# Two transformer layers with cross-attention, rotary self-attention and feed-forward blocks

A Trainium2 kernel in raw Bass, and a series of changes to it. Each change is traced through the code, then its result is given.

The kernel first loads constants and runs a `prep` stream that splits weights into high and low parts and projects the context. It then handles two layers over eight batch entries, with the attention steps of entry `i + 1` placed beside the feed-forward steps of entry `i` inside `eng.Fori(0, B - 1)`. SP issues DMAs, PE does matmuls and transposes into eight PSUM banks, ACT and DVE empty the banks, and Pool handles parts of normalisation, rotary embedding and masking. Every engine walks the same step lists; `signals`, which reads `SIGNALS`, states how many increments each engine gives per step, and `Stream.after` turns these counts into the semaphore values that order readers behind writers. In `phases` each engine also waits for all counts of the preceding streams before it enters a layer.

## The inputs

The reference program's inputs, by name, type and shape:

~~~text
x: float32 [8, 512, 256]
ctx_1024: float32 [8, 64, 256]
L0_xattn_Wq: float32 [256, 256]
L0_xattn_bq: float32 [256]
L0_xattn_Wk: float32 [256, 256]
L0_xattn_bk: float32 [256]
L0_xattn_Wv: float32 [256, 256]
L0_xattn_bv: float32 [256]
L0_xattn_Wo: float32 [256, 256]
L0_xattn_bo: float32 [256]
L0_xattn_W1: float32 [256, 1024]
L0_xattn_b1: float32 [1024]
L0_xattn_W2: float32 [1024, 256]
L0_xattn_b2: float32 [256]
L1_xattn_ln1_g: float32 [256]
L1_xattn_ln1_b: float32 [256]
L1_xattn_sa_wq: float32 [256, 256]
L1_xattn_sa_bq: float32 [256]
L1_xattn_sa_wk: float32 [256, 256]
L1_xattn_sa_bk: float32 [256]
L1_xattn_sa_wv: float32 [256, 256]
L1_xattn_sa_bv: float32 [256]
L1_xattn_sa_wo: float32 [256, 256]
L1_xattn_sa_bo: float32 [256]
L1_xattn_ln2_g: float32 [256]
L1_xattn_ln2_b: float32 [256]
L1_xattn_ca_wq: float32 [256, 256]
L1_xattn_ca_bq: float32 [256]
L1_xattn_ca_wk: float32 [256, 256]
L1_xattn_ca_bk: float32 [256]
L1_xattn_ca_wv: float32 [256, 256]
L1_xattn_ca_bv: float32 [256]
L1_xattn_ca_wo: float32 [256, 256]
L1_xattn_ca_bo: float32 [256]
L1_xattn_ln3_g: float32 [256]
L1_xattn_ln3_b: float32 [256]
L1_xattn_fc1_w: float32 [256, 1024]
L1_xattn_fc1_b: float32 [1024]
L1_xattn_fc2_w: float32 [1024, 256]
L1_xattn_fc2_b: float32 [256]
~~~

## The kernel

This version passes the check below. Parts that the changes do not touch are left out, as marked.

~~~python
from contextlib import ExitStack
import concourse.bass as bass
import numpy as np
from concourse import mybir
F32 = mybir.dt.float32
F32R = mybir.dt.float32r
BF16 = mybir.dt.bfloat16
ACT = mybir.ActivationFunctionType
ALU = mybir.AluOpType
AX = mybir.AxisListType
P = 128
B = 8
T = 512
NT = T // P
D = 256
KT = D // P
H = 16
HD = D // H
S = 64
FF = 1024
FC = FF // P
PAIRS = H // 2
GROUPS = H // 4
VW = 32
PART = 3 * HD
EPS = 1e-5
SELF_BASE, SELF_MAX = (0, 64), (48, 112)
CROSS_BASE, CROSS_MAX = (0, 48), (96, 97)
CROSS_ROWS = 98
PEAK_BANKS = [[(0, 3, 0, 512)], [(0, 2, 0, 384), (0, 0, 384, 128)],
              [(1, 3, 0, 512)], [(1, 2, 0, 384), (1, 0, 384, 128)],
              [(0, 1, 0, 256), (1, 1, 256, 256)]]
SCORE_BANKS = [[(0, 0, 0, 512)], [(0, 1, 0, 384), (0, 3, 384, 128)],
               [(1, 0, 0, 512)], [(1, 1, 0, 384), (1, 3, 384, 128)],
               [(0, 2, 0, 256), (1, 2, 256, 256)]]
SIGNALS = {
# ... lines 37 to 44 left out
    "values": {"pe": 1, "dve": 1},
    "peak": {"pe": 1, "dve": 1},
    "cpeak": {"pe": 1, "dve": 1},
    "shift": {"pe": 1, "act": 1},
    "score": {"pe": 1, "act": 1, "pool": 1},
    "cscore": {"pe": 1, "act": 1},
    "weigh": {"pe": 1, "act": 1},
# ... lines 52 to 59 left out
    "fold": {"pe": 1, "dve": 2},
    "scale_bias": {"dve": 1},
    "cturn": {"pe": 1, "dve": 1},
    "ckeys": {"pe": 1, "act": 1, "dve": 1},
    "crows": {"pe": 1, "dve": 1},
    "crope": {"pool": 1, "dve": 2},
    "cflip": {"pe": 1, "act": 1, "dve": 1},
    "cvals": {"pe": 1, "dve": 1},
}
def signals(step):
    n = SIGNALS[step[0]]
    return {**n, "pe": 2} if step[0] in ("peak", "score") and step[2] == 4 else n
READER = {"turn": "dve", "dense": "dve", "heads": "dve", "values": "dve", "peak": "dve",
          "cpeak": "dve", "shift": "act", "score": "act", "cscore": "act", "tokens": "dve",
          "rows": "dve", "up": "act", "weigh": "act", "cweigh": "act",
          "fold": "dve", "cturn": "dve", "ckeys": "dve", "crows": "dve", "cflip": "dve",
          "cvals": "dve"}
ENGINES = ("pe", "act", "dve", "pool")
COST = {"turn": 4, "dense": 12, "heads": 12, "values": 12, "peak": 6, "cpeak": 3, "shift": 2,
        "score": 5, "cscore": 3, "weigh": 16, "cweigh": 8, "tokens": 4, "rows": 12,
        "up": 12, "down": 12}
class Stream:
    def __init__(self, ctx, nc, name, steps, ring, acc):
        self.steps = steps
        self.n = {e: 0 for e in ENGINES}
        self.first = {e: {} for e in ENGINES}
        self.bank, users = {}, {}
        self.before = {}
        order = []
        for step in steps:
            for e, k in signals(step).items():
                self.first[e][step] = self.n[e]
                self.n[e] += k
            if step[0] in ("weigh", "cweigh"):
                banks = (acc[0],)
            elif step[0] == "out":
                order.append((step, acc, True))
                continue
            elif step[0] == "down":
                if step[-1] == 0:
                    order.append((step, acc, False))
                continue
            elif step[0] in READER:
                banks = (ring[sum(len(o[1]) == 1 and o[1][0] in ring for o in order) % len(ring)],)
                self.bank[step] = banks[0]
            else:
                continue
            order.append((step, banks, True))
        for lap in range(2):
            for step, banks, _ in order:
                for b in banks:
                    if lap and step[0] != "out":
                        self.before[step] = users[b]
                    users[b] = (step, lap)
        self.sem = {e: ctx.enter_context(nc.semaphore(f"{name}_{e}_done")) for e in ENGINES}
    def after(self, b, engine, step, k=None):
        n = signals(step)[engine]
        k = n if k is None else k
        return b * self.n[engine] + (self.n[engine] + self.first[engine][step] + k)
    def bank_free(self, b, step):
        old, lap = self.before[step]
        who = "dve" if old[0] == "out" else READER[old[0]]
        value = self.after(b, who, old)
        return self.sem[who], value if lap else value - self.n[who]
    def start(self, engine, eng):
        eng.sem_inc(self.sem[engine], self.n[engine])
def self_steps():
    def peaks(pair):
        return [("peak", pair, s) for s in range(5)]
    def scores(pair):
        return [("score", pair, s) for s in range(5)]
    def beside(a, b):
        out = []
        for k in range(max(len(a), len(b))):
            out += a[k:k + 1] + b[k:k + 1]
        return out
# ... lines 136 to 151 left out
def leave_steps(tag):
    return ([("tokens", tag, i) for i in range(NT)] + [("turn", "a" + tag, g) for g in range(KT)]
            + [("rows", tag, r) for r in range(2)])
# ... lines 155 to 179 left out
def beside(ffn, att):
    total = [sum(COST.get(s[0], 0) for s in x) for x in (ffn, att)]
    at, done, out = [0, 0], [0, 0], []
    while at[0] < len(ffn) or at[1] < len(att):
        x = 0 if at[1] >= len(att) or (
            at[0] < len(ffn) and done[0] * total[1] <= done[1] * total[0]) else 1
        step = (ffn, att)[x][at[x]]
        out.append((x, step))
# ... lines 188 to 190 left out
WEIGHTS = [
# ... lines 192 to 195 left out
FOLDS = {"wq1": ("g1", "h1", 0.25, "bq1"), "wk1": ("g1", "h1", 1.0, "bk1"),
# ... lines 197 to 211 left out
ROWS = ["bo0", "b20", "bq1", "bk1", "bv1", "bo1", "bcq1", "bco1", "b21"]
CTX_ROWS = ["bv0", "bck1", "bcv1"]
CTX_W = ["ck0", "cv0", "ck1", "cv1"]
COLS = {"bq0": 0, "bk0": 2, "g1": 4, "h1": 6, "g2": 8, "h2": 10, "g3": 12, "h3": 14,
        "b10": 16, "b11": 24}
N_COLS = 32
def build(nc, d):
    with ExitStack() as ctx:
        def sb(name, shape, dt=F32, c=ctx):
            return c.enter_context(nc.sbuf_tensor(name, shape, dt))
        def hi_lo(name, shape, c=ctx):
            return [sb(f"{name}_{x}", shape, F32R, c) for x in ("hi", "lo")]
        def sem(name):
            return ctx.enter_context(nc.semaphore(name))
        bounce = {n: nc.dram_tensor(f"bounce_{n}", [2, D, T], F32, kind="Internal").ap()
                  for n in ("q0", "q", "k", "r")}
        ctx_keys = nc.dram_tensor("ctx_keys", [2, 2, D, B * S], F32, kind="Internal").ap()
        ctx_vals = nc.dram_tensor("ctx_vals", [2, P, B, PAIRS * VW], F32, kind="Internal").ap()
        x_mid = nc.dram_tensor("x_mid", [B, T, D], F32, kind="Internal").ap()
        ident = sb("ident", [P, P])
        ident_bf = sb("ident_bf", [P, P], BF16)
        mask2 = sb("mask2", [P, 2 * P], BF16)
        rope_cos = sb("rope_cos", [P, NT, 8])
        rope_sin = sb("rope_sin", [P, NT, 2, 8])
# ... lines 236 to 239 left out
        W = [{}, {}]
# ... lines 241 to 247 left out
        kstack = sb("kstack", [P, PAIRS, T], F32R)
        vself = sb("vself", [P, NT, H, VW])
        probs_b = sb("probs_b", [P, 8, T])
        with ExitStack() as c:
            stage = [sb(f"stage{i}", [P, FC * D], c=c) for i in range(3)]
            ctx_in = sb("ctx_in", [P, NT, D], c=c)
            ctx_t = sb("ctx_t", [P, KT, B * S], c=c)
            ctx_w = {n: sb(f"ctx_{n}", [P, KT, D], c=c) for n in CTX_W}
            ctx_rows = sb("ctx_rows", [P, len(CTX_ROWS), D], c=c)
            key_ones = sb("key_ones", [1, 2, PAIRS, 2 * S], c=c)
            ctx_cos = sb("ctx_cos", [P, 8], c=c)
            ctx_sin = sb("ctx_sin", [P, 2, 8], c=c)
            k_raw, k_sin, k_rot = (sb(n, [P, NT, D], c=c) for n in ("k_raw", "k_sin", "k_rot"))
            kdense = [hi_lo(f"kdense{x}", [P, KT, B * S], c) for x in range(2)]
            v_all = [sb(f"v_all{x}", [P, B, PAIRS, VW], c=c) for x in range(2)]
        qstack = sb("qstack", [P, PAIRS, T], F32R)
        turned = hi_lo("turned", [P, KT, T])
        fturned = hi_lo("fturned", [P, KT, T])
        x_in = sb("x_in", [P, NT, D])
# ... lines 267 to 289 left out
        bank = [ctx.enter_context(nc.psum_tensor(f"bank{i}", [P, 512], F32)) for i in range(8)]
        def prob(k):
            return probs_a[:, k, :] if k < 8 else probs_b[:, k - 8, :]
        def self_prob(pair, slot):
            return prob(pair % 3 * 5 + slot)
        def row(name):
            return rows_bc[:, ROWS.index(name), :]
        def col(name, k=0):
            return cols[:, COLS[name] + k:COLS[name] + k + 1]
# ... lines 299 to 302 left out
        order = [beside(ffn[x].steps, att[x].steps) for x in range(2)]
        consts_loaded = sem("consts_loaded")
        passed = sem("passed")
        ctx_loaded = sem("ctx_loaded")
        stage_loaded = [sem(f"stage_loaded{i}") for i in range(3)]
# ... lines 308 to 311 left out
        decoder_ready = sem("decoder_ready")
        x_loaded = [sem(f"x_loaded{x}") for x in range(2)]
        context_loaded = [sem(f"context_loaded{x}") for x in range(2)]
        bounced = {n: sem(f"bounced_{n}") for n in bounce}
        stacked = {n: sem(f"stacked_{n}") for n in bounce}
        max_loaded = [{("c", 0): sem("max_loaded0_c")},
                      {("c", 0): sem("max_loaded1_c"),
                       **{("s", g): sem(f"max_loaded_s{g}") for g in range(GROUPS)}}]
        stored = [sem(f"stored{x}") for x in range(2)]
        N_CONSTS = 9
        JOBS = [(layer, w) for layer in range(2) for w in WEIGHTS[layer]]
        def phases(eng, name, part, prepare, between):
            for s in streams:
                if s.n.get(name):
                    s.start(name, eng)
            prepare()
            for step in prep.steps:
                part(prep, 0, 0, step)
            for x in range(2):
                for s in ([prep], [att[0], ffn[0]])[x]:
                    for e in ENGINES:
                        if s.n[e]:
                            eng.wait_ge(s.sem[e], s.n[e] * (1 + (1 if s is prep else B)))
                between(x)
                for step in att[x].steps:
                    part(att[x], x, 0, step)
                with eng.Fori(0, B - 1) as i:
                    for ahead, step in order[x]:
                        part((ffn, att)[ahead][x], x, i + ahead, step)
                for step in ffn[x].steps:
                    part(ffn[x], x, B - 1, step)
        def apart(eng):
            eng.sem_inc(passed, 1)
        def gain_of(name, k):
            gain, _, factor, _ = FOLDS[name]
            return quarter[:, {"g1": 0, "g2": 2}[gain] + k:{"g1": 0, "g2": 2}[gain] + k + 1] \
                if factor != 1.0 else col(gain, k)
        def rope_parts(name, i):
            if name == "qk":
                return [(qk_raw[:, i % 2, :], qk_rot[:, i, :], qk_sin[:, i % 2, :], i)]
            return [(qk_raw[:, i % 2, n * D:(n + 1) * D], qk_rot[:, 2 * i + n, 0:D],
                     qk_sin[:, i % 2, n * D:(n + 1) * D], 2 * i + n) for n in range(2)]
        block = ctx.enter_context(nc.Block())
        @block.sync
        def _(sp):
            def prepare():
                sp.dma_start(ident[:], d["ident"]).then_inc(consts_loaded, 16)
                sp.dma_start(cols[:], d["cols"]).then_inc(consts_loaded, 16)
                sp.dma_start(rows_bc[:].rearrange("p a b -> p (a b)"),
                             d["rows"].to_broadcast([P, len(ROWS) * D])).then_inc(consts_loaded, 16)
                load_weight(0)
                sp.dma_start(ctx_in[:], d["ctx"].rearrange("(n p) d -> p n d", p=P))\
# ... lines 364 to 366 left out
                      .then_inc(ctx_loaded, 16)
                load_weight(1)
                load_weight(2)
                sp.dma_start(ctx_rows[:].rearrange("p a b -> p (a b)"),
                             d["ctx_rows"].to_broadcast([P, len(CTX_ROWS) * D]))\
                  .then_inc(ctx_loaded, 16)
                sp.dma_start(ctx_cos[:], d["ctx_cos"]).then_inc(consts_loaded, 16)
                sp.dma_start(ctx_sin[:].rearrange("p a b -> p (a b)"), d["ctx_sin"])\
                  .then_inc(consts_loaded, 16)
                sp.dma_start(ident_bf[:], d["ident_bf"]).then_inc(consts_loaded, 16)
                sp.dma_start(mask2[:], d["mask2"]).then_inc(consts_loaded, 16)
                sp.dma_start(rope_cos[:].rearrange("p a b -> p (a b)"), d["rope_cos"])\
                  .then_inc(consts_loaded, 16)
                sp.dma_start(rope_sin[:].rearrange("p a b c -> p (a b c)"), d["rope_sin"])\
                  .then_inc(consts_loaded, 16)
                sp.wait_ge(kctx_cleared, 4)
                for p in range(2):
                    sp.dma_start(kctx[CROSS_MAX[p]:CROSS_MAX[p] + 1, :, :].bitcast(F32),
                                 key_ones[0:1, p, :, :]).then_inc(kctx_ones, 16)
            def load_weight(j):
                layer, (w, name, kt, n) = JOBS[j]
                if j >= 3:
                    old = (JOBS[j - 3][0], JOBS[j - 3][1][0])
                    sp.wait_ge(prep.sem["dve"], prep.after(0, "dve", ("split_w", *old)))
                    if ("fold", old[1]) in prep.first["pe"] and old[0] == 1:
                        sp.wait_ge(prep.sem["pe"], prep.after(0, "pe", ("fold", old[1])))
                sp.dma_start(stage[j % 3][:, 0:kt * n].rearrange("p (k n) -> p k n", k=kt),
# ... lines 394 to 407 left out
            def stack(s, x, b, name):
                key = "q0" if x == 0 else name
                last = ("dense", "q", 1) if x == 0 else ("turn", name, 1)
                dense = turned if name == "k" else qdense
                sp.wait_ge(s.sem["dve"], s.after(b, "dve", last))
                for h in range(2):
                    sp.dma_start(bounce[key][h].rearrange("(g p) n -> p g n", p=P),
                                 dense[h][:].bitcast(F32)).then_inc(bounced[key], 16)
                sp.wait_ge(bounced[key], b * 32 + 32)
                into = kstack if name == "k" else qstack
                start = SELF_BASE if x and name in "qk" else CROSS_BASE
                parts = (0, 0, 1) if name == "k" else (0, 1, 0)
                for p in range(2):
                    for n, h in enumerate(parts):
                        src = bounce[key][h].rearrange("(t two e) n -> two e t n", two=2, e=HD)
                        at = start[p] + n * HD
                        sp.dma_start(into[at:at + HD, :, :].bitcast(F32), src[p])\
                          .then_inc(stacked[key], 16)
            def part(s, x, b, step):
                kind = step[0]
                if kind == "split_w":
                    j = [(a, w[0]) for a, w in JOBS].index(step[1:]) + 3
                    if j < len(JOBS):
                        load_weight(j)
                elif kind == "fetch":
                    last = ("turn", "x", 1) if x == 0 else ("turn", "y", 1)
                    sp.wait_ge(s.sem["pe"], s.after(b, "pe", last) - s.n["pe"])
                    apart(sp)
                    sp.wait_ge(s.sem["pool"], s.after(b, "pool", ("base", "c")) - s.n["pool"])
                    apart(sp)
                    src = (d["x"], x_mid)[x][b]
                    sp.dma_start(x_in[:], src.rearrange("(n p) d -> p n d", p=P))\
                      .then_inc(x_loaded[x], 16)
                elif kind == "context":
                    sp.wait_ge(s.sem["pe"],
                               s.after(b, "pe", ("cweigh", GROUPS - 1)) - s.n["pe"])
                    apart(sp)
                    for p in range(2):
                        for n, h in enumerate((0, 0, 1)):
                            src = ctx_keys[x, h].rearrange("(t two e) (b s) -> two b e t s",
                                                           two=2, e=HD, s=S)
                            at = CROSS_BASE[p] + n * HD
                            sp.dma_start(kctx[at:at + HD, :, S * p:S * p + S].bitcast(F32),
                                         src[p, b]).then_inc(context_loaded[x], 16)
                    sp.dma_start(vctx[:].rearrange("p t c -> p (t c)"), ctx_vals[x, :, b, :])\
                      .then_inc(context_loaded[x], 16)
                elif kind == "stack":
                    stack(s, x, b, step[1])
                elif kind == "maxrow":
                    _, tag, g = step
                    loaded = max_loaded[x][tag, g]
                    sp.wait_ge(s.sem["act"], s.after(b, "act", ("shift", tag, g)))
                    heads, first, at = (4, 2 * g, SELF_MAX) if tag == "s" else (H, 0, CROSS_MAX)
                    for p in range(2):
                        sp.dma_start(qstack[at[p]:at[p] + 1, first:first + heads // 2, :]
                                     .bitcast(F32),
                                     max_row[p:heads:2, g % 2, :].bitcast(F32))\
                          .then_inc(loaded, 16)
                elif kind == "out":
                    sp.wait_ge(s.sem["dve"], s.after(b, "dve", step))
                    apart(sp)
                    dst = (x_mid, d["out"])[x][b]
                    sp.dma_start(dst.rearrange("(n p) d -> p n d", p=P), fbase[:])\
                      .then_inc(stored[x], 16)
            for x in range(2):
                sp.sem_inc(stored[x], 16)
            phases(sp, "sp", part, prepare, between)
            sp.wait_ge(stored[1], 16 * (B + 1))
        @block.tensor
        def _(pe):
            def mm(out, stationary, moving, start, stop, at=None, **kw):
                if at is not None:
                    kw["tile_position"] = at
                return nc.tensor.matmul(out, stationary, moving, start=start, stop=stop, **kw)
# ... lines 482 to 486 left out
            def tile(t, i, k, a, n=P):
                return t[i][:, k, a:a + n]
            def transposes(s, x, b, step):
                name, g = step[1:]
                if name == "x" and x == 0:
                    pe.wait_ge(x_loaded[0], b * 16 + 16)
                    src = x_in
                elif name == "f" and x == 0:
                    a = att[0]
                    pe.wait_ge(a.sem["dve"], a.after(b, "dve", ("rows", "c", 1)))
# ... lines 497 to 516 left out
            def part(s, x, b, step):
# ... lines 518 to 550 left out
                elif kind == "peak":
# ... lines 552 to 555 left out
                    for n, (p, i, at, n_keys) in enumerate(PEAK_BANKS[slot]):
                        rows_ = slice(SELF_BASE[p], SELF_BASE[p] + PART)
                        if slot == 4 and n == 1:
                            last.then_inc(s.sem["pe"], 1)
                            pe.wait_ge(s.sem["pe"], s.after(b, "pe", step, 1))
# ... lines 561 to 563 left out
                    if slot in (0, 2):
                        last = mm(out[:, 3 * P:], ident_bf[:], mask2[:, 0:P], False, True)
                    elif slot in (1, 3):
                        last = mm(out[:, 2 * P:], ident_bf[:], mask2[:], False, True)
                    else:
                        last = mm(out[:].rearrange("p (a q) -> p a q", a=2)[:, :, P:],
                                  ident_bf[:], mask2[:].rearrange("p (a q) -> p a q", a=2),
                                  False, True)
                elif kind == "cpeak":
# ... lines 573 to 583 left out
                elif kind == "shift":
                    _, tag, g = step
                    made = ("peak", 2 * g + 1, 4) if tag == "s" else ("cpeak", NT - 1, 1)
                    pe.wait_ge(s.sem["dve"], s.after(b, "dve", made))
                    n = 4 if tag == "s" else H
                    for i in range(NT):
                        last = nc.tensor.transpose(out[0:n, i * P:(i + 1) * P],
                                                   neg_max[:, i, n * g:n * g + n], ident[:])
                elif kind == "score":
                    _, pair, slot = step
                    if pair % 2 == 0 and slot == 0:
                        pe.wait_ge(max_loaded[x]["s", pair // 2], b * 32 + 32)
                    for n, (p, i, at, n_q) in enumerate(SCORE_BANKS[slot]):
                        rows_ = slice(SELF_BASE[p], SELF_BASE[p] + PART + 1)
                        if slot == 4 and n == 1:
                            last.then_inc(s.sem["pe"], 1)
                            pe.wait_ge(s.sem["pe"], s.after(b, "pe", step, 1))
# ... lines 601 to 609 left out
                elif kind == "weigh":
                    g = step[1]
                    pe.wait_ge(s.sem["pool"], s.after(b, "pool", ("score", 2 * g + 1, 4)))
                    if g == 0:
                        pe.wait_ge(s.sem["dve"], s.after(b, "dve", ("values", 1)))
# ... lines 615 to 617 left out
                            slot = next(k for k in range(5) for e in SCORE_BANKS[k]
                                        if e[:2] == (p, i))
                            at, n_q = next(e[2:] for e in SCORE_BANKS[slot] if e[:2] == (p, i))
                            last = mm(out[32 * j:32 * j + VW, i * P:], vself[:, i, 4 * g + j, :],
                                      self_prob(pair, slot)[:, at:at + n_q],
                                      i == 0, i == NT - 1, (0, 32 * j))
                elif kind == "cweigh":
                    g = step[1]
                    pe.wait_ge(s.sem["act"], s.after(b, "act", ("cscore", 2 * g + 1)))
                    apart(pe)
                    for j in range(4):
                        t, p = 2 * g + j // 2, j % 2
                        last = mm(out[32 * j:32 * j + VW, :], vctx[S * p:S * p + S, t, :],
                                  prob(t)[S * p:S * p + S, :], True, True, (S * p, 32 * j))
                elif kind == "tokens":
                    _, tag, i = step
                    pe.wait_ge(s.sem["act"], s.after(
                        b, "act", ("weigh" if tag == "s" else "cweigh", GROUPS - 1)))
                    for g in range(GROUPS):
                        last = nc.tensor.transpose(out[:, g * P:(g + 1) * P],
                                                   out_t[:, g, i * P:(i + 1) * P], ident[:])
                elif kind == "up":
                    c = step[1]
# ... lines 641 to 643 left out
                elif kind == "down":
# ... lines 645 to 650 left out
                    for i in range(NT):
                        for n, (h, w) in enumerate(((0, 0), (0, 1), (1, 0))):
                            last = mm(bank[6 + i // 2][:, i % 2 * D:(i % 2 + 1) * D],
                                      hid[h][:, c % 2, i * P:(i + 1) * P],
                                      W[x]["w2"][w][:, c, :],
                                      c == 0 and i % 2 == 0 and n == 0, c == FC - 1 and n == 2,
                                      skip_group_check=True)
                elif kind == "fold":
                    w = step[1]
                    j = [a for a, w_ in enumerate(JOBS) if w_[0] == 1 and w_[1][0] == w][0]
                    _, shift, _, _ = FOLDS[w + "1"]
                    n = JOBS[j][1][3]
                    raw = stage[j % 3][:, 0:KT * n].rearrange("p (k n) -> p k n", k=KT)
                    pe.wait_ge(stage_loaded[j % 3], 16 * (j // 3 + 1))
                    pe.wait_ge(consts_loaded, 16 * N_CONSTS)
                    if w == "w1":
                        for c in range(FC):
# ... lines 668 to 674 left out
                elif kind == "cturn":
                    g = step[1]
                    pe.wait_ge(ctx_loaded, 6 * 16)
                    pe.wait_ge(consts_loaded, 16 * N_CONSTS)
                    for i in range(NT):
                        last = nc.tensor.transpose(out[:, i * P:(i + 1) * P],
                                                   ctx_in[:, i, g * P:(g + 1) * P], ident[:])
                elif kind == "ckeys":
                    g = step[1]
# ... lines 684 to 694 left out
                elif kind == "cflip":
                    g = step[1]
                    pe.wait_ge(s.sem["dve"], s.after(b, "dve", ("crope", NT - 1)))
                    for i in range(NT):
                        last = nc.tensor.transpose(out[:, i * P:(i + 1) * P],
                                                   k_rot[:, i, g * P:(g + 1) * P], ident[:])
                elif kind == "cvals":
                    _, layer, bb = step
# ... lines 703 to 709 left out
            def between(x):
                if x == 1:
                    pe.wait_ge(decoder_ready, 4)
            phases(pe, "pe", part, lambda: None, between)
        @block.scalar
        def _(act):
            def part(s, x, b, step):
                kind = step[0]
                if "act" not in SIGNALS[kind]:
                    return
                if "pe" in SIGNALS[kind]:
                    act.wait_ge(s.sem["pe"], s.after(b, "pe", step))
                src = bank[s.bank[step]] if step in s.bank else bank[3]
                if kind == "turn":
                    name, g = step[1:]
                    into = {"q": qdense, "r": qdense, "f": fturned}.get(name, turned)
                    last = nc.scalar.activation(into[0][:, g, :], src[:], ACT.Copy)
                elif kind == "dense":
                    g = step[2]
                    last = nc.scalar.activation(qdense[0][:, g, :], src[:], ACT.Identity,
                                                bias=col("bq0", g))
                elif kind == "shift":
                    _, tag, g = step
                    n = 4 if tag == "s" else H
                    last = nc.scalar.activation(max_row[0:n, g % 2, :], src[0:n, :], ACT.Copy)
                elif kind == "score":
                    last = nc.scalar.activation(self_prob(*step[1:]), src[:], ACT.Exp)
                elif kind == "cscore":
                    last = nc.scalar.activation(prob(step[1]), src[:], ACT.Exp)
                elif kind in ("weigh", "cweigh"):
                    last = nc.scalar.activation(out_t[:, step[1], :], src[:], ACT.Copy)
                elif kind == "up":
                    c = step[1]
                    old = s.after(b, "pool", ("split", (c - 2) % FC))
                    act.wait_ge(s.sem["pool"], old - (s.n["pool"] if c < 2 else 0))
                    last = nc.scalar.activation(gelu[:, c % 2, :], src[:], ACT.Gelu_apprx_tanh,
                                                bias=col(("b10", "b11")[x], c))
                elif kind == "split_w":
                    _, layer, w = step
                    j = [(a, w_[0]) for a, w_ in JOBS].index((layer, w))
                    _, name, kt, n = JOBS[j][1]
                    raw = stage[j % 3][:, 0:kt * n].rearrange("p (k n) -> p k n", k=kt)
                    act.wait_ge(stage_loaded[j % 3], 16 * (j // 3 + 1))
                    if layer and name in FOLDS:
                        gain, _, factor, _ = FOLDS[name]
                        if factor != 1.0:
                            act.wait_ge(s.sem["dve"], s.after(b, "dve", ("scale_bias",)))
                        for k in range(kt):
                            last = nc.scalar.activation(W[layer][w][0][:, k, :], raw[:, k, :],
                                                        ACT.Copy, scale=gain_of(name, k))
                    else:
                        last = nc.scalar.activation(W[layer][w][0][:], raw, ACT.Copy,
                                                    scale=0.25 if (layer, w) == (0, "wq") else 1.0)
                elif kind == "ckeys":
                    g = step[1]
                    last = nc.scalar.activation(kdense[0][0][:, g, :], src[:], ACT.Identity,
                                                bias=col("bk0", g))
                elif kind == "cflip":
                    last = nc.scalar.activation(kdense[1][0][:, step[1], :], src[:], ACT.Copy)
                last.then_inc(s.sem["act"], 1)
            def prepare():
                act.wait_ge(consts_loaded, 16 * N_CONSTS)
            phases(act, "act", part, prepare, lambda x: None)
        @block.vector
        def _(dve):
            def own(s, b, step, k):
                dve.wait_ge(s.sem["dve"], s.after(b, "dve", step, k))
            def split_rest(into, src, high):
                return nc.vector.tensor_tensor(into, src, high.bitcast(F32), ALU.subtract)
            def part(s, x, b, step):
                kind = step[0]
                done = s.sem["dve"]
                if "dve" not in SIGNALS[kind]:
                    return
                if "act" in SIGNALS[kind] and kind not in ("split_w",):
                    dve.wait_ge(s.sem["act"], s.after(b, "act", step))
                elif "pe" in SIGNALS[kind]:
                    dve.wait_ge(s.sem["pe"], s.after(b, "pe", step))
                src = bank[s.bank[step]] if step in s.bank else None
                if kind == "stats":
                    n = step[1]
                    rows_ = x_hand if n == 2 else x_in
                    own_tile = n // 2
                    if n == 0:
                        dve.wait_ge(x_loaded[x], b * 16 + 16)
                    else:
                        a = att[x]
                        own(a, b, ("rows", "s" if n == 1 else "c", 1), 1)
                    for i in range(NT):
                        last = nc.vector.bn_stats(stats[own_tile][:, i, :], rows_[:, i, :])
                    last.then_inc(done, 1)
                    own(s, b, step, 1)
                    apart(dve)
                    for i in range(NT):
                        last = nc.vector.bn_aggr(moments[own_tile][:, i, :],
                                                 stats[own_tile][:, i, :])
                elif kind == "norm":
                    n = step[1]
                    rows_, into = (x_hand, ffeed) if n == 2 else (x_in, feed)
                    dve.wait_ge(s.sem["pool"], s.after(b, "pool", ("stats", n)))
                    for i in range(NT):
                        last = nc.vector.tensor_scalar(
# ... lines 812 to 848 left out
                elif kind == "values":
                    r = step[1]
                    for n in range(2):
                        last = nc.vector.tensor_tensor(
                            vself[:, 2 * r + n, :, 0:HD],
                            src[:, n * D:(n + 1) * D].rearrange("p (h e) -> p h e", e=HD),
                            row("bv1").rearrange("p (h e) -> p h e", e=HD), ALU.add)
                elif kind == "peak":
                    _, pair, slot = step
                    if slot == 4:
# ... lines 859 to 879 left out
                elif kind == "rows":
                    _, tag, r = step
                    dve.wait_ge(s.sem["pool"], s.after(b, "pool", ("base", tag)))
                    if tag == "c" and r == 0:
                        f = ffn[x]
                        dve.wait_ge(f.sem["pool"], f.after(b, "pool", ("base", "f"))
# ... lines 886 to 897 left out
                elif kind == "out":
                    dve.wait_ge(s.sem["pe"], s.after(b, "pe", ("down", FC - 1)))
                    dve.wait_ge(s.sem["pool"], s.after(b, "pool", ("base", "f")))
                    for r in range(2):
                        last = nc.vector.tensor_tensor(
                            fbase[:, 2 * r:2 * r + 2, :],
                            bank[6 + r][:].rearrange("p (a n) -> p a n", a=2),
                            fbase[:, 2 * r:2 * r + 2, :], ALU.add)
                elif kind == "scale_bias":
                    for k in range(KT):
                        nc.vector.tensor_scalar_mul(quarter[:, k:k + 1], col("g1", k), 0.25)
                        nc.vector.tensor_scalar_mul(quarter[:, 2 + k:3 + k], col("g2", k), 0.25)
                    last = nc.vector.tensor_scalar_mul(
                        cols[:, COLS["bq0"]:COLS["bq0"] + KT],
                        cols[:, COLS["bq0"]:COLS["bq0"] + KT], 0.25)
                elif kind == "split_w":
                    _, layer, w = step
                    j = [(a, w_[0]) for a, w_ in JOBS].index((layer, w))
                    _, name, kt, n = JOBS[j][1]
                    raw = stage[j % 3][:, 0:kt * n].rearrange("p (k n) -> p k n", k=kt)
                    hi, lo = W[layer][w]
                    dve.wait_ge(s.sem["act"], s.after(b, "act", step))
                    if layer and name in FOLDS:
                        own(s, b, ("scale_bias",), 1)
                        for k in range(kt):
# ... lines 923 to 983 left out
            def prepare():
                dve.wait_ge(consts_loaded, 16 * N_CONSTS)
                dve.wait_ge(ctx_loaded, 16 * 6)
                dve.wait_ge(v_cleared, 4)
            phases(dve, "dve", part, prepare, lambda x: None)
        @block.gpsimd
        def _(pool):
            def swapped(ap):
                return ap.rearrange("p (h two e) -> p h two e", two=2, e=8)[:, :, ::-1, :]
# ... lines 993 to 997 left out
            def part(s, x, b, step):
                kind = step[0]
                done = s.sem["pool"]
                if "pool" not in SIGNALS[kind]:
                    return
                if kind == "base":
                    tag = step[1]
                    a = att[x]
                    if tag == "f":
                        pool.wait_ge(a.sem["dve"], a.after(b, "dve", ("rows", "c", 1)))
                        pool.wait_ge(stored[x], b * 16 + 16)
                        args = (fbase[:], x_hand[:], row(("b20", "b21")[x]))
                    else:
                        if x and tag == "c":
                            pool.wait_ge(s.sem["dve"], s.after(b, "dve", ("rows", "s", 1)))
                        else:
                            pool.wait_ge(x_loaded[x], b * 16 + 16)
                            pool.wait_ge(s.sem["dve"], s.after(b, "dve", ("rows", "c", 1))
                                         - s.n["dve"])
                        name = "bo0" if x == 0 else {"s": "bo1", "c": "bco1"}[tag]
                        args = (base[:], x_in[:], row(name))
                    last = nc.gpsimd.tensor_tensor(
                        args[0], args[1], args[2].unsqueeze(1).to_broadcast([P, NT, D]), ALU.add)
                elif kind == "stats":
                    n = step[1] // 2
                    pool.wait_ge(s.sem["dve"], s.after(b, "dve", step))
                    apart(pool)
                    nc.gpsimd.tensor_scalar(inv_std[n][:], moments[n][:, :, 1], EPS, None,
                                            ALU.add).then_inc(done, 1)
                    pool.wait_ge(done, s.after(b, "pool", step, 1))
                    last = nc.gpsimd.tensor_tensor(inv_std[n][:], inv_std[n][:], half[:], ALU.pow)
                elif kind == "rope":
                    _, name, i = step
                    pool.wait_ge(s.sem["dve"], s.after(b, "dve", ("heads", name, i)))
                    for raw, _, sin, k in rope_parts(name, i):
                        last = times_sine(sin, raw, rope_sin[:, k, :, :])
                elif kind == "score":
                    _, pair, slot = step
                    pool.wait_ge(s.sem["act"], s.after(b, "act", step))
                    apart(pool)
                    if slot in (0, 2):
                        t = self_prob(pair, slot)[:, 0:P].unsqueeze(1)
                    elif slot in (1, 3):
                        t = self_prob(pair, slot).rearrange("p (a q) -> p a q", q=P)[:, 0:4:3, :]
                    else:
                        t = self_prob(pair, slot).rearrange("p (a q) -> p a q", q=P)[:, 0:4:2, :]
                    last = nc.gpsimd.affine_select(
                        out=t, in_=t, compare_op=ALU.is_ge, fill=0.0, base=0,
                        pattern=[[0, t.shape[1]], [1, P]], channel_multiplier=-1)
                elif kind == "split":
                    c = step[1]
                    pool.wait_ge(s.sem["dve"], s.after(b, "dve", step))
                    last = nc.gpsimd.tensor_tensor(hid_lo[:, c % 2, :], gelu[:, c % 2, :],
                                                   hid_hi[:, c % 2, :].bitcast(F32),
                                                   ALU.subtract)
                elif kind == "crope":
                    i = step[1]
                    pool.wait_ge(s.sem["dve"], s.after(b, "dve", ("crows", i // 2)))
                    last = times_sine(k_sin[:, i, :], k_raw[:, i, :], ctx_sin[:])
                last.then_inc(done, 1)
# ... lines 1058 to 1076 left out
                    pool.wait_ge(decoder_ready, 3)
                    nc.gpsimd.memset(vself[:, :, :, HD:HD + 1], 1.0).then_inc(decoder_ready, 1)
            phases(pool, "pool", part, prepare, between)
def rope_tables(positions):
    inv = np.float32(1.0) / np.float32(10000.0) ** (np.arange(0, HD, 2, dtype=np.float32)
                                                    / np.float32(HD))
    angle = positions.astype(np.float32)[:, None] * inv[None, :]
    return np.cos(angle).astype(np.float32), np.sin(angle).astype(np.float32)
def constants():
    import ml_dtypes
    cos, sin = rope_tables(np.arange(T))
    signed = np.stack([-sin, sin], axis=1)
    ccos, csin = rope_tables(np.arange(P) % S)
    csigned = np.stack([-csin, csin], axis=1)
    behind = np.where(np.arange(P)[None, :] > np.arange(P)[:, None], -1e30, 0.0)
    return {
        "ident": np.eye(P, dtype=np.float32),
        "ident_bf": np.eye(P).astype(ml_dtypes.bfloat16),
        "mask2": np.concatenate([behind, behind], axis=1).astype(ml_dtypes.bfloat16),
        "rope_cos": np.ascontiguousarray(cos.reshape(NT, P, 8).transpose(1, 0, 2)).reshape(P, -1),
        "rope_sin": np.ascontiguousarray(
            signed.reshape(NT, P, 2, 8).transpose(1, 0, 2, 3)).reshape(P, -1),
        "ctx_cos": ccos, "ctx_sin": csigned.reshape(P, -1),
    }
def kernel(**inputs):
    import concourse.bacc as bacc
    from concourse.bass_utils import run_bass_kernel_spmd
    a = {k: np.ascontiguousarray(v) for k, v in inputs.items()}
    l0 = {k[len("L0_xattn_"):]: v for k, v in a.items() if k.startswith("L0_")}
    l1 = {k[len("L1_xattn_"):]: v for k, v in a.items() if k.startswith("L1_")}
    def columns(v):
        return v.reshape(-1, P).T
# ... lines 1109 to 1114 left out
    arrays = {
# ... lines 1116 to 1119 left out
        "ck0": l0["Wk"], "cv0": l0["Wv"], "ck1": l1["ca_wk"], "cv1": l1["ca_wv"],
        "rows": np.concatenate([rows[n] for n in ROWS])[None, :],
        "ctx_rows": np.concatenate([rows[n] for n in CTX_ROWS])[None, :],
        "cols": np.ascontiguousarray(np.concatenate([columns(cols[n]) for n in COLS], axis=1)),
        **constants(),
    }
    nc = bacc.Bacc("TRN2", target_bir_lowering=False, num_devices=1)
    d = {n: nc.dram_tensor(f"in_{n}", v.shape, mybir.dt.from_np(v.dtype), kind="ExternalInput").ap()
         for n, v in arrays.items()}
    d["out"] = nc.dram_tensor("out_x", (B, T, D), F32, kind="ExternalOutput").ap()
    build(nc, d)
    r = run_bass_kernel_spmd(nc, [{f"in_{n}": v for n, v in arrays.items()}], core_ids=[0])
    return r.results[0]["out_x"]
~~~

## The check

Each version is built for the chip and then run in the instruction-level simulator with its race detector on. The run must end, and the outputs must be finite and agree with the reference within bounds. A version can fail by a data race (a PSUM bank conflict among them), a semaphore race, a deadlock, NaN or inf, wrong values, a read of memory that it has not written, or a refusal by the build. The simulator fills memory that was never written with NaN and refuses most reads of bytes that still belong to an earlier tile.

## Change 1, to the kernel above

~~~diff
--- before.py
+++ after.py
@@ -254,6 +254,7 @@
             ctx_t = sb("ctx_t", [P, KT, B * S], c=c)
             ctx_w = {n: sb(f"ctx_{n}", [P, KT, D], c=c) for n in CTX_W}
             ctx_rows = sb("ctx_rows", [P, len(CTX_ROWS), D], c=c)
+            behind = sb("behind", [P, P], c=c)
             key_ones = sb("key_ones", [1, 2, PAIRS, 2 * S], c=c)
             ctx_cos = sb("ctx_cos", [P, 8], c=c)
             ctx_sin = sb("ctx_sin", [P, 2, 8], c=c)
@@ -318,7 +319,7 @@
                       {("c", 0): sem("max_loaded1_c"),
                        **{("s", g): sem(f"max_loaded_s{g}") for g in range(GROUPS)}}]
         stored = [sem(f"stored{x}") for x in range(2)]
-        N_CONSTS = 9
+        N_CONSTS = 8
         JOBS = [(layer, w) for layer in range(2) for w in WEIGHTS[layer]]
         def phases(eng, name, part, prepare, between):
             for s in streams:
@@ -373,8 +374,7 @@
                 sp.dma_start(ctx_cos[:], d["ctx_cos"]).then_inc(consts_loaded, 16)
                 sp.dma_start(ctx_sin[:].rearrange("p a b -> p (a b)"), d["ctx_sin"])\
                   .then_inc(consts_loaded, 16)
-                sp.dma_start(ident_bf[:], d["ident_bf"]).then_inc(consts_loaded, 16)
-                sp.dma_start(mask2[:], d["mask2"]).then_inc(consts_loaded, 16)
+                sp.dma_start(behind[:], d["behind"]).then_inc(consts_loaded, 16)
                 sp.dma_start(rope_cos[:].rearrange("p a b -> p (a b)"), d["rope_cos"])\
                   .then_inc(consts_loaded, 16)
                 sp.dma_start(rope_sin[:].rearrange("p a b c -> p (a b c)"), d["rope_sin"])\
@@ -904,6 +904,9 @@
                             bank[6 + r][:].rearrange("p (a n) -> p a n", a=2),
                             fbase[:, 2 * r:2 * r + 2, :], ALU.add)
                 elif kind == "scale_bias":
+                    nc.vector.tensor_copy(ident_bf[:], ident[:])
+                    for k in range(2):
+                        nc.vector.tensor_copy(mask2[:, k * P:(k + 1) * P], behind[:])
                     for k in range(KT):
                         nc.vector.tensor_scalar_mul(quarter[:, k:k + 1], col("g1", k), 0.25)
                         nc.vector.tensor_scalar_mul(quarter[:, 2 + k:3 + k], col("g2", k), 0.25)
@@ -1088,11 +1091,10 @@
     signed = np.stack([-sin, sin], axis=1)
     ccos, csin = rope_tables(np.arange(P) % S)
     csigned = np.stack([-csin, csin], axis=1)
-    behind = np.where(np.arange(P)[None, :] > np.arange(P)[:, None], -1e30, 0.0)
+    behind = np.where(np.arange(P)[None, :] > np.arange(P)[:, None], -1e30, 0.0).astype(np.float32)
     return {
         "ident": np.eye(P, dtype=np.float32),
-        "ident_bf": np.eye(P).astype(ml_dtypes.bfloat16),
-        "mask2": np.concatenate([behind, behind], axis=1).astype(ml_dtypes.bfloat16),
+        "behind": behind,
         "rope_cos": np.ascontiguousarray(cos.reshape(NT, P, 8).transpose(1, 0, 2)).reshape(P, -1),
         "rope_sin": np.ascontiguousarray(
             signed.reshape(NT, P, 2, 8).transpose(1, 0, 2, 3)).reshape(P, -1),
~~~

The two bf16 constants `ident_bf` and `mask2` are no longer loaded by DMA; one fp32 `behind` is loaded instead, DVE makes both in `scale_bias`, and `N_CONSTS` becomes 8. Two things are to be checked: whether PE reads `ident_bf` and `mask2` only after copies that carry no increment of their own have finished, and whether `behind` holds its loaded values until both copies have read it.

PE reads both tiles in the attention step `peak`, as in `last = mm(out[:, 3 * P:], ident_bf[:], mask2[:, 0:P], False, True)`. In `scale_bias` the three copies stand before five more DVE instructions, and the step counts one increment. The Trainium skill's PSUM page says that VectorE's queue is strict FIFO and that an increment attached to an engine instruction fires on completion. Before any attention step, `phases` makes PE wait for `prep.sem["dve"]` at twice `prep.n["dve"]`, which includes `scale_bias`. Both tiles are complete by then.

Eight DMAs raise `consts_loaded`: `ident`, `cols`, `rows_bc`, `ctx_cos`, `ctx_sin`, `behind`, `rope_cos` and `rope_sin`. DVE waits in `prepare` for `16 * N_CONSTS`, which is 128 and needs all eight. `behind` lives on `c`, which closes before `qstack`, `turned` and `x_in` are allocated. Those are filled by layer steps such as `stack`, `turn` and `fetch`, and each writing engine first passes the same `phases` waits. Both copies read the loaded values.

Verdict: it passes the check.

Result: the version passed the check.

## Change 2, to the kernel above

~~~diff
--- before.py
+++ after.py
@@ -341,7 +341,7 @@
                 for step in ffn[x].steps:
                     part(ffn[x], x, B - 1, step)
         def apart(eng):
-            eng.sem_inc(passed, 1)
+            eng.wait_ge(consts_loaded, 16)
         def gain_of(name, k):
             gain, _, factor, _ = FOLDS[name]
             return quarter[:, {"g1": 0, "g2": 2}[gain] + k:{"g1": 0, "g2": 2}[gain] + k + 1] \
@@ -432,7 +432,6 @@
                 elif kind == "fetch":
                     last = ("turn", "x", 1) if x == 0 else ("turn", "y", 1)
                     sp.wait_ge(s.sem["pe"], s.after(b, "pe", last) - s.n["pe"])
-                    apart(sp)
                     sp.wait_ge(s.sem["pool"], s.after(b, "pool", ("base", "c")) - s.n["pool"])
                     apart(sp)
                     src = (d["x"], x_mid)[x][b]
~~~

The helper `apart` now waits for `consts_loaded` to reach 16 instead of incrementing `passed`, and the first of its two calls in SP's `fetch` is removed. Two things are to be checked: whether the wait on `consts_loaded` at 16 is well defined and already satisfied wherever `apart` is called, and whether the waits around each former increment still hold back the instruction that follows them.

Nine DMAs of 16 raise `consts_loaded` to 144. ACT and DVE wait in `prepare` for `16 * N_CONSTS`, which is 144, ahead of all their `prep` steps. The printed calls of `apart` stand in layer steps: `fetch`, `context`, `out`, `cweigh`, `stats` and `score`. Before the first layer starts, `phases` makes every engine wait for the `prep` counts at `s.n[e]` times 2, and ACT and DVE reach theirs only behind 144. When a wait for 16 is reached, all nine increments are already ordered before it, so it does not matter which DMA finished first.

In `fetch`, the waits on `s.sem["pe"]` and `s.sem["pool"]` follow each other on SP, then comes the new wait, then the DMA into `x_in`. The skill's DMA page says that a semaphore wait happens on the issuing sequencer before dispatch. The removed call raised `passed`, for which no printed line waits, and waited for nothing itself, so both waits still hold that DMA. Elsewhere, `own(s, b, step, 1)` still precedes `bn_aggr`, and the `cscore` wait still precedes the matmuls of `cweigh`.

Verdict: it passes the check.

Result: the version passed the check.

## Change 3, on top of change 1

~~~diff
--- before.py
+++ after.py
@@ -319,7 +319,7 @@
                       {("c", 0): sem("max_loaded1_c"),
                        **{("s", g): sem(f"max_loaded_s{g}") for g in range(GROUPS)}}]
         stored = [sem(f"stored{x}") for x in range(2)]
-        N_CONSTS = 8
+        N_CONSTS = 9
         JOBS = [(layer, w) for layer in range(2) for w in WEIGHTS[layer]]
         def phases(eng, name, part, prepare, between):
             for s in streams:
@@ -1086,7 +1086,6 @@
     angle = positions.astype(np.float32)[:, None] * inv[None, :]
     return np.cos(angle).astype(np.float32), np.sin(angle).astype(np.float32)
 def constants():
-    import ml_dtypes
     cos, sin = rope_tables(np.arange(T))
     signed = np.stack([-sin, sin], axis=1)
     ccos, csin = rope_tables(np.arange(P) % S)
~~~

The constant `N_CONSTS` is set to 9, and the import of `ml_dtypes` is taken out of `constants`. Two things are to be checked: whether nothing left in `constants` uses the name `ml_dtypes`, and whether the DMAs that increment `consts_loaded` bring it to the `16 * N_CONSTS` for which PE, ACT and DVE wait.

In the version it starts from, `behind` ends in `.astype(np.float32)`, `ident` is `np.eye(P, dtype=np.float32)`, and the rope tables come from `rope_tables` as float32. None of these expressions names `ml_dtypes`, so `constants` still builds its arrays.

In SP's `prepare` the DMAs into `ident`, `cols`, `rows_bc`, `ctx_cos`, `ctx_sin`, `behind`, `rope_cos` and `rope_sin` each add 16 to `consts_loaded`. That is 8 times 16, or 128. With `N_CONSTS = 9` the waits ask for 144.

ACT stops at `act.wait_ge(consts_loaded, 16 * N_CONSTS)` in `prepare`, before its first step. DVE stops at the same wait in its own `prepare`, and PE stops at it in `cturn` or `fold`, whichever its step list gives first. SP has issued its eight DMAs; its `load_weight` from the fourth job on waits for DVE's `split_w` count, which DVE cannot give. Pool's `crope` waits for DVE's `crows`. The semaphore stays at 128, 16 short, and the engines that wait for it never move.

Verdict: it deadlocks.

Result: the version deadlocked.

~~~text
DeadlockException: Deadlock detected!
simulate(): machine quiescent with 17 timeline(s) still parked — deadlock:
  The program has branches, so an instruction said to be still to come may never run.
  Core 0: ACT is stuck at I-3868 (EventSemaphore, just before kernel.py:761): consts_loaded (Sem120) is 128 and must be >= 144. Everything found on this core that adds to it has run; SP I-70 (DMACopy, kernel.py:380) is the last in program order.
  Core 0: PE is stuck at I-451 (Matmult, kernel.py:680): consts_loaded (Sem120) is 128 and must be >= 144. Everythi
~~~

## Change 4, to the kernel above

~~~diff
--- before.py
+++ after.py
@@ -66,9 +66,6 @@
     "cflip": {"pe": 1, "act": 1, "dve": 1},
     "cvals": {"pe": 1, "dve": 1},
 }
-def signals(step):
-    n = SIGNALS[step[0]]
-    return {**n, "pe": 2} if step[0] in ("peak", "score") and step[2] == 4 else n
 READER = {"turn": "dve", "dense": "dve", "heads": "dve", "values": "dve", "peak": "dve",
           "cpeak": "dve", "shift": "act", "score": "act", "cscore": "act", "tokens": "dve",
           "rows": "dve", "up": "act", "weigh": "act", "cweigh": "act",
@@ -87,7 +84,7 @@
         self.before = {}
         order = []
         for step in steps:
-            for e, k in signals(step).items():
+            for e, k in SIGNALS[step[0]].items():
                 self.first[e][step] = self.n[e]
                 self.n[e] += k
             if step[0] in ("weigh", "cweigh"):
@@ -113,7 +110,7 @@
                     users[b] = (step, lap)
         self.sem = {e: ctx.enter_context(nc.semaphore(f"{name}_{e}_done")) for e in ENGINES}
     def after(self, b, engine, step, k=None):
-        n = signals(step)[engine]
+        n = SIGNALS[step[0]][engine]
         k = n if k is None else k
         return b * self.n[engine] + (self.n[engine] + self.first[engine][step] + k)
     def bank_free(self, b, step):
~~~

The function `signals` is removed, and `Stream.__init__` and `Stream.after` take their counts directly from `SIGNALS`, which gives every `peak` and `score` step one PE increment. Two things are to be checked: whether `n["pe"]` and `first["pe"]` match the increments that PE issues in every step, slot 4 included, and whether a reader of a slot 4 bank waits until both matmul groups have finished.

`SIGNALS["peak"]` is `{"pe": 1, "dve": 1}`, so `first["pe"]` now advances by one for slot 4. PE still gives two increments there: `last.then_inc(s.sem["pe"], 1)` between the groups when `slot == 4 and n == 1`, and the step's own at its end. Each slot 4 step of `peak` or `score` thus issues one increment more than `n["pe"]` counts.

Let v be the count before the first slot 4 `peak`; no earlier step has drifted, since `score` needs maxima made from `peak`. PE's inner wait is `s.after(b, "pe", step, 1)`, which is v + 1. DVE's wait is `s.after(b, "pe", step)` with k equal to 1, also v + 1.

The increment after the first group, columns 0 to 255, releases both engines. PE writes columns 256 to 511 of the bank while DVE reads that same bank, and nothing orders the two. The Trainium skill's PSUM page names two engines in one bank and quadrant at once a collision. The later drift of counts is a second fault, met only after this step.

Verdict: it fails with a data race.

Result: the version failed with a data race.

~~~text
PsumBankConflict: PSUM bank conflict (core 0): PE WRITE(bank1) and the earlier DVE READ(bank1) both use PSUM bank 1, partitions 0-31, and nothing orders them: the earlier instruction is DVE instruction #409 and engine PE is only synchronized with DVE instructions through #405. Two engines may not access one 2048-byte PSUM bank within the same 32-partition quadrant at the same time, reads included and whether or not their bytes overlap (here partitions 0-127 on DVE and 0-127 on PE): the bank is one single-ported RAM per partition and the hardware does not arbitrate. On trn2 the NEFF runs to completion and NRT reports TRAINIUM_NC_ERROR_TYPE_PSUM_COLLISION (NRT_EXEC_COMPLETED_WITH_ERR, code 1004), a colliding read can return corrupted data and a colliding Activation or DVE write is mostly dropped; measured for every pairing of a PE write, an Activation read or write and a DVE read or write in one block, clean across quadrants and across banks. Order the two with a semaphore wait, or put them on different banks. (neuron-cc's scheduler fences such pairs, in a pass concourse does not run; Tile serializes the accesses to each PSUM bank.)
[cut]
~~~
